# A change to a kernel

A Trainium2 kernel in raw Bass. Each change is traced through the code before it is run; then its result is given, and at the end why.

## The inputs

The reference program's inputs, by name, type and shape:

~~~text
x: float32 [4, 512, 128]
ctx_768: float32 [4, 32, 96]
L0_xattn_Wq: float32 [128, 128]
L0_xattn_bq: float32 [128]
L0_xattn_Wk: float32 [96, 128]
L0_xattn_bk: float32 [128]
L0_xattn_Wv: float32 [96, 128]
L0_xattn_bv: float32 [128]
L0_ffn_Wg: float32 [128, 8]
L0_ffn_alpha: float32 [8]
L0_ffn_ln_w: float32 [8, 128]
L0_ffn_ln_b: float32 [8, 128]
L0_ffn_fc1_w: float32 [8, 128, 512]
L0_ffn_fc1_b: float32 [8, 512]
L0_ffn_fc2_w: float32 [8, 512, 128]
L0_ffn_fc2_b: float32 [8, 128]
L1_xattn_Wq: float32 [128, 128]
L1_xattn_bq: float32 [128]
L1_xattn_Wk: float32 [96, 128]
L1_xattn_bk: float32 [128]
L1_xattn_Wv: float32 [96, 128]
L1_xattn_bv: float32 [128]
L1_xattn_Wo: float32 [128, 128]
L1_xattn_bo: float32 [128]
L1_ffn_rw1: float32 [128, 128]
L1_ffn_rb1: float32 [128]
L1_ffn_rw2: float32 [128, 8]
L1_ffn_rb2: float32 [8]
L1_ffn_we1: float32 [8, 128, 512]
L1_ffn_be1: float32 [8, 512]
L1_ffn_we2: float32 [8, 512, 128]
L1_ffn_be2: float32 [8, 128]
~~~

## The kernel

This version passes the check below. Parts that the changes do not touch are left out, as marked.

~~~python
from contextlib import ExitStack
import concourse.bass as bass
from concourse import mybir
F32 = mybir.dt.float32
BF16 = mybir.dt.bfloat16
I32 = mybir.dt.int32
U32 = mybir.dt.uint32
ALU = mybir.AluOpType
ACT = mybir.ActivationFunctionType
AX = mybir.AxisListType
P = 128
BATCHES, SEQ, D = 4, 512, 128
TB = SEQ // P
NT = BATCHES * TB
TOKENS = BATCHES * SEQ
KEYS, CTX = 32, 96
HEADS = 16
HD = D // HEADS
GROUP = P // KEYS
E, F = 8, 512
FC = F // P
TOP = 2
EPS = 1e-5
CLAMP = 10000.0
BIG = 3.4e38
REGION = TOKENS + P
PAD_ROW = E * REGION
FFN_TILES = (TOP * TOKENS + E * (P - 1)) // P
MAP = FFN_TILES + 1
W_ROW = D + 4
AT_DEST, AT_GATE = D, D + 1
NOWHERE = 1 << 20
UNROLL = 4
LOOPS = (FFN_TILES - 2) // UNROLL
assert FFN_TILES == 39 and LOOPS == 9
R_B1, R_LNW = {0: 0, 1: E * FC}, 2 * E * FC
R_LNB = R_LNW + E
R_RB1 = R_LNB + E
R_BV = R_RB1 + 1
R_BQ, R_BK = {1: R_BV + 1}, {1: R_BV + 2}
N_SMALL = R_BV + 3
R_BK[0], R_BQ[0] = N_SMALL, N_SMALL + 1
N_FIRST = 2
AT_B1, AT_B2, AT_NORM = F, F + FC, F + FC + D
W_TABLE = [AT_NORM + 2, AT_NORM]
STAGED = 4
def one(i):
    return bass.ds(i, 1)
def reached(j, n):
    return not isinstance(j, int) or j >= n
def build(nc, a, out, sent, contrib):
    with ExitStack() as ctx:
        def sb(name, shape, dt=F32):
            return ctx.enter_context(nc.sbuf_tensor(name, shape, dt))
        sems = {}
        def sem(name):
            if name not in sems:
                sems[name] = ctx.enter_context(nc.semaphore(name))
            return sems[name]
        bank = [ctx.enter_context(nc.psum_tensor(f"bank{i}", [P, 512], F32)) for i in range(8)]
        x_sb = sb("x_sb", [P, NT, D])
        ident = sb("ident", [P, P])
        ones_f = sb("ones_f", [P, P])
# ... lines 64 to 68 left out
        tile_no = sb("tile_no", [P, MAP])
        minus_half = sb("minus_half", [P, NT])
        zero_i = sb("zero_i", [P, 2], I32)
        pool_carrier = sb("pool_carrier", [P, UNROLL, 2], I32)
# ... lines 73 to 100 left out
        out_bias = sb("out_bias", [1, BATCHES, D])
        bn = sb("bn", [P, NT, 6])
        mv = sb("mv", [P, NT, 2])
        var_eps = sb("var_eps", [P, NT])
        rstd = sb("rstd", [P, NT])
        shift_a = sb("shift_a", [P, NT])
        z_a = sb("z_a", [P, TB, D])
        zT_a = sb("zT_a", [P, SEQ])
# ... lines 109 to 123 left out
        rest = sb("rest", [P, TB, E])
        best = sb("best", [P, TOP, TB])
        tied = sb("tied", [P, TB, E])
        key = sb("key", [P, TOP, TB])
        hot = sb("hot", [P, TOP, TB, E])
        picked = sb("picked", [P, TB, E], BF16)
        picked_now = sb("picked_now", [P, E])
        picked_before = sb("picked_before", [P, E], BF16)
        row_of = sb("row_of", [P, TB, E])
        spread = sb("spread", [P, TOP, TB, E])
        slot_f = sb("slot_f", [P, TOP, TB])
        slot = sb("slot", [P, BATCHES, TOP, TB], I32)
        gap = sb("gap", [P, TB])
        ratio = sb("ratio", [P, TB])
        total = sb("total", [P, TB])
        gate = sb("gate", [P, TOP, TB])
        alpha_hot = sb("alpha_hot", [P, TOP, TB, E])
        alpha_of = sb("alpha_of", [P, TOP, TB])
        row = sb("row", [P, NT, TOP, W_ROW])
        count = sb("count", [P, E])
        pad_at = sb("pad_at", [P, E], I32)
# ... lines 145 to 159 left out
        y_out = sb("y_out", [P, UNROLL, D])
        back = sb("back", [P, BATCHES, TOP, TB, D])
        max_all = sb("max_all", [P, NT, HEADS])
        max_clip = sb("max_clip", [P, NT, HEADS])
        nan_seen = sb("nan_seen", [P, NT])
        nan_junk = sb("nan_junk", [P, 2, HEADS * KEYS], BF16)
        nan_sum = sb("nan_sum", [P, 1])
# ... lines 167 to 180 left out
        SCALE = [float(D) ** -0.5, float(HD) ** -0.5]
        N_SMALL_DMAS = 10
        LOGITS = (6, 7)
        WEIGHED = (7, 1)
        block = ctx.enter_context(nc.Block())
        def steps(*stages):
            for step in range(BATCHES + max(lag for _, lag in stages)):
                for stage, lag in stages:
                    if 0 <= step - lag < BATCHES:
                        stage(step - lag)
        def nth(l, b):
            return l * BATCHES + b + 1
        def loads_before(l, u):
            return l * len(range(u, FFN_TILES, UNROLL))
        def vec(ap):
            return ap.rearrange("(o n) -> o n", o=1)
        @block.sync
        def _(sp):
# ... lines 199 to 228 left out
            for l in range(2):
                sp.wait_ge(sem("pad_known"), l + 1)
                for e in range(E):
                    r = sp.value_load(pad_at[0:1, e:e + 1], min_val=0, max_val=PAD_ROW - P)
                    sp.dma_start(sent[l][bass.ds(r, P), :], pad_tile[:, :]).then_inc(sem("pad_written"), 16)
                sp.wait_ge(sem("map_ready"), l + 1)
                sp.wait_ge(sem("pad_written"), 16 * (2 + E * (l + 1)))
                sp.wait_ge(sem("rows_sent"), 16 * TOP * NT * (l + 1))
                before = l * FFN_TILES
                def load(i, c):
                    j = UNROLL * i + c
                    if reached(j, UNROLL):
                        sp.wait_ge(sem("x_turned"), before + j - UNROLL + 1)
                        sp.wait_ge(sem("meta_ready"), before + j - UNROLL + 1)
                    r = sp.value_load(row_base[0:1, one(j)], min_val=0, max_val=PAD_ROW)
                    sp.dma_start(xs[:, c % UNROLL, :], sent[l][bass.ds(r, P), :]).then_inc(sem(f"xs_loaded_{c % UNROLL}"), 16)
# ... lines 245 to 261 left out
        def _(pool):
            g = nc.gpsimd
            def power_a(order, n0, n1):
                pool.wait_ge(sem("var_ready_a"), order)
                g.tensor_tensor(rstd[:, n0:n1], var_eps[:, n0:n1], minus_half[:, 0:n1 - n0], ALU.pow).then_inc(sem("rstd_ready_a"), 1)
            def power_r(l, b):
                k = TOP if l == 0 else 1
                pool.wait_ge(sem("var_ready_r"), nth(l, b))
                g.tensor_tensor(rstd_r[:, b, 0:k, :], var_r[:, b, 0:k, :], minus_half[:, 0:k * TB].rearrange("p (k t) -> p k t", k=k),
                                ALU.pow).then_inc(sem("rstd_ready_r"), 1)
# ... lines 272 to 290 left out
            g.iota(tile_no[:, :], pattern=[[1, MAP]], base=0, channel_multiplier=0, allow_small_or_imprecise_dtypes=True)
            power_a(2, TB, NT)
            g.affine_select(out=earlier[:, :], in_=earlier[:, :], compare_op=ALU.is_gt, fill=0.0, base=0,
                            pattern=[[1, P]], channel_multiplier=-1).then_inc(sem("consts_ready"), 1)
            g.iota(pad_tile[:, AT_DEST:AT_DEST + 1].bitcast(I32), pattern=[[0, 1]], base=NOWHERE,
                   channel_multiplier=0).then_inc(sem("pad_tile_ready"), 2)
            for k in range(TOP):
                g.iota(row[:, :, k, AT_DEST:AT_DEST + 1].bitcast(I32), pattern=[[P, NT], [0, 1]], base=k * TOKENS,
                       channel_multiplier=1)
            g.affine_select(out=head_mask[:, :], in_=head_mask[:, :], compare_op=ALU.is_ge, fill=0.0, base=0,
# ... lines 301 to 310 left out
            m.then_inc(sem("k_wide_ready"), 1)
            last_place = pool.to_reg(TOP * TOKENS - 1)
            def scatter_ffn(l):
                before = l * FFN_TILES
                def copy_meta(i, c):
                    j, s = UNROLL * i + c, c % UNROLL
                    pool.wait_ge(sem(f"xs_loaded_{s}"), 16 * (loads_before(l, s) + i + c // UNROLL + 1))
                    if reached(j, UNROLL):
                        pool.wait_ge(sem("y_gated"), before + j - UNROLL + 1)
                        pool.wait_ge(sem(f"y_sent_{s}"), 16 * (loads_before(l, s) + i + c // UNROLL))
                    g.tensor_tensor(meta[:, s, :].bitcast(I32), xs[:, s, AT_DEST:AT_DEST + 2].bitcast(I32), zero_i[:, :], ALU.add)\
                        .then_inc(sem("meta_ready"), 1)
                def send(i, c):
                    j, s = UNROLL * i + c, c % UNROLL
                    pool.wait_ge(sem("meta_ready"), before + j + 1)
                    pool.wait_ge(sem("y_gated"), before + j + 1)
                    g.tensor_tensor(pool_carrier[:, s, :], zero_i[:, :], zero_i[:, :], ALU.add)
                    pool.indirect_dma_start(
                        out=contrib[l], out_offset=bass.IndirectOffsetOnAxis(ap=meta[:, s, 0:1].bitcast(I32), axis=0),
                        in_=y_out[:, s, :], in_offset=None, bounds_check=last_place, oob_is_err=False)\
                        .then_inc(sem(f"y_sent_{s}"), 16)
                def body(i, c):
                    j = UNROLL * i + c
                    if not isinstance(j, int) or j + 1 < FFN_TILES:
                        copy_meta(i, c + 1)
                    send(i, c - 1)
# ... lines 337 to 345 left out
            def scatter_rows(l, b, t0, t1):
                pool.wait_ge(sem("slots_ready"), nth(l, b))
                pool.wait_ge(sem("rows_copied"), nth(l, b))
                pool.wait_ge(sem("rows_gated"), nth(l, b))
                for t in range(t0, t1):
                    for k in range(TOP):
                        pool.indirect_dma_start(
                            out=sent[l], out_offset=bass.IndirectOffsetOnAxis(ap=slot[:, b, k, t:t + 1], axis=0),
                            in_=row[:, TB * b + t, k, :], in_offset=None).then_inc(sem("rows_sent"), 16)
            def sum_back(l, b):
                pool.wait_ge(sem(f"back_{b}"), 16 * TOP * (l + 1))
                g.tensor_tensor(back[:, b, 0, :, :], back[:, b, 0, :, :], back[:, b, 1, :, :], ALU.add).then_inc(sem("back_summed"), 1)
            SPLIT = (TB - 1, TB // 2)
# ... lines 359 to 378 left out
        def _(pe):
            mm = nc.tensor.matmul
            def warm_up(n, dst):
                for _ in range(n):
                    mm(dst[:, :].rearrange("p (o q) -> p o q", o=4), nothing[:, :], nothing[:, :].unsqueeze(1).broadcast_to([P, 4, P]),
                       start=True, stop=True)
            def meanwhile(n, dst, lag):
                return (lambda b: warm_up(n, dst), lag)
            def keys(l, dst):
                mm(dst[:, 0:P], wk[l][:, :], ctxT[:, :], start=True, stop=True).then_inc(sem("k_ready"), 1)
            def values(l, dst):
                mm(dst[:, :].rearrange("p (b d) -> p b d", b=BATCHES), ones_f[0:1, :],
                   bias_row[0:1, l:l + 1, :].broadcast_to([1, BATCHES, D]), start=True, stop=False)
                for b in range(BATCHES):
                    m = mm(dst[:, D * b:D * (b + 1)], ctxT4[:, b, :, :].rearrange("c g k -> c (g k)"),
                           wv[l][:, :], start=False, stop=(b == BATCHES - 1))
                m.then_inc(sem("v_ready"), 1)
            def setup():
                pe.wait_ge(sem("nothing_ready"), 1)
                warm_up(6, bank[7])
                pe.wait_ge(sem("ident_ready"), 1)
                pe.wait_ge(sem("ctx_loaded"), 16)
                nc.tensor.transpose(bank[1][0:CTX, 0:P], ctx_sb[:, :], ident[:, :]).then_inc(sem("ctx_turned"), 1)
                warm_up(8, bank[7])
                pe.wait_ge(sem("first_loaded"), 16 * (N_FIRST + 1))
                nc.tensor.transpose(bank[0][:, 0:N_FIRST], first_rows[:, :], ident[0:N_FIRST, 0:N_FIRST]).then_inc(sem("cols_turned"), 1)
# ... lines 405 to 410 left out
            def turn(n, l, b, src, dst):
                pe.wait_ge(sem(f"z_ready_{n}"), nth(l, b))
                for t in range(TB):
                    m = nc.tensor.transpose(dst[:, P * t:P * (t + 1)], src[:, t, :], ident[:, :])
                m.then_inc(sem(f"z_turned_{n}"), 1)
            def turn_a0(b):
                turn("a", 0, b, z_a, bank[0])
            def project_q0(b):
                pe.wait_ge(sem("zT_copied_a"), nth(0, b))
                mm(bank[1][:, :], wq[0][:, :], zT_a[:, :], start=True, stop=True).then_inc(sem("q_done"), 1)
            def scores0(b):
                pe.wait_ge(sem("qT_copied"), nth(0, b))
                pe.wait_ge(sem("kT_ready"), 1)
                for t in range(TB):
                    m = mm(bank[2][:, KEYS * t:KEYS * (t + 1)], qT[:, b % 2, P * t:P * (t + 1)], kT[:, 0, KEYS * b:KEYS * (b + 1)],
                           start=True, stop=True)
                m.then_inc(sem("scores_done0"), 1)
            def turn_probs0(b):
                if b == 0:
                    pe.wait_ge(sem("v_wide_ready"), 1)
                pe.wait_ge(sem("probs_ready0"), b + 1)
                nc.tensor.transpose(bank[3][:, 0:P], shifted[:, :, :].rearrange("p t k -> p (t k)"), ident[:, :])\
                    .then_inc(sem("probs_turned0"), 1)
            def attend0(b):
                pe.wait_ge(sem("probsT_copied0"), b + 1)
                mm(bank[4][:, :], probsT[:, :], v_wide[:, b, :, :].rearrange("p t d -> p (t d)"), start=True, stop=True)\
                    .then_inc(sem("att_done"), 1)
            def turn_r(l, b):
                turn("r", l, b, z_r[:, b % 2, :, :], bank[5])
            def logits(l, b):
                pe.wait_ge(sem("zT_copied_r"), nth(l, b))
                if l == 0:
                    pe.wait_ge(sem("router_loaded0"), 16 * 2)
                feat, w = zT_r, wg
                if l == 1:
                    pe.wait_ge(sem("router_silu"), b + 1)
                    feat, w = hidT, rw2
                for t in range(TB):
                    m = mm(bank[LOGITS[l]][:, E * t:E * (t + 1)], feat[:, P * t:P * (t + 1)], w[:, :], start=True, stop=True)
                m.then_inc(sem("logits_done"), 1)
            def hidden1(b):
                pe.wait_ge(sem("zT_copied_r"), nth(1, b))
                mm(bank[0][:, :], rw1[:, :], zT_r[:, :], start=True, stop=True).then_inc(sem("router_hidden"), 1)
            def rank(l, b):
                pe.wait_ge(sem("picked_ready"), nth(l, b))
                pe.wait_ge(sem("consts_ready"), 1)
                rank = bank[6][:, 64:64 + TB * E]
                chosen = picked[:, :, :].rearrange("p t e -> p (t e)")
                mm(rank, earlier[:, :], chosen, start=True, stop=False)
                for s in range(1, TB):
                    mm(rank[:, E * s:], ones_b[:, :], chosen[:, 0:E * (TB - s)], start=False, stop=False)
                mm(rank.rearrange("p (t e) -> p t e", e=E), ones_b[:, :], picked_before[:, :].unsqueeze(1).broadcast_to([P, TB, E]),
                   start=False, stop=True).then_inc(sem("rank_done"), 1)
            def count_experts(l):
                pe.wait_ge(sem("picked_summed"), nth(l, BATCHES - 1))
                pe.wait_ge(sem("rank_read"), nth(l, BATCHES - 1))
                mm(bank[6][:, 0:E], ones_b[:, :], picked_before[:, :], start=True, stop=True).then_inc(sem("counts_done"), 1)
            def prepare(b):
                if b == 0:
                    pe.wait_ge(sem("attn_loaded1"), 16 * 4)
                    pe.wait_ge(sem("ctx_mean_ready"), 1)
                    pe.wait_ge(sem("small_loaded"), 16 * N_SMALL_DMAS)
                    mm(bank[5][:, P:P + BATCHES], wv[1][:, :], ctx_mean[:, :], start=True, stop=True)
                    keys(1, bank[5])
                    nc.tensor.transpose(bank[6][:, 0:N_SMALL], small_rows[:, :], ident[0:N_SMALL, 0:N_SMALL]).then_inc(sem("cols_turned"), 1)
            def finish_preparing():
                values(1, bank[0])
                for n in range(BATCHES):
                    m = mm(bank[1][0:1, D * n:D * (n + 1)], v_mean[:, n:n + 1], wo[:, :], start=True, stop=True)
                m.then_inc(sem("even_row_done"), 1)
            def ffn(l):
                before = l * FFN_TILES
                def turn_rows(i, c):
                    j, s = UNROLL * i + c, c % UNROLL
                    pe.wait_ge(sem(f"xs_loaded_{s}"), 16 * (loads_before(l, s) + i + c // UNROLL + 1))
                    if reached(j, 2):
                        pe.wait_ge(sem("xT_ready"), before + j - 1)
                    nc.tensor.transpose(bank[c % 2][:, 0:P], xs[:, s, 0:D], ident[:, :]).then_inc(sem("x_turned"), 1)
                def up(i, c):
                    j, h = UNROLL * i + c, c % 2
                    pe.wait_ge(sem("xT_ready"), before + j + 1)
                    pe.wait_ge(sem("staged"), before + j + 1)
                    if reached(j, 2):
                        pe.wait_ge(sem("hid_biased"), before + j - 1)
                    for f in range(FC):
                        m = mm(bank[2 + h][:, P * f:P * (f + 1)], staged[:, c % STAGED, P * f:P * (f + 1)], xT[:, h, :],
                               start=True, stop=True)
                    m.then_inc(sem("up_done"), 1)
                def down(i, c):
                    j, h = UNROLL * i + c, c % 2
                    e = pe.value_load(expert[0:1, one(j)], min_val=0, max_val=E - 1)
                    pe.wait_ge(sem("hid_ready"), before + j + 1)
                    if reached(j, 2):
                        pe.wait_ge(sem("y_biased"), before + j - 1)
                    for f in range(FC):
                        m = mm(bank[4 + h][:, 0:D], hid[:, h, P * f:P * (f + 1)],
                               w2[l][:, one(e), f, :].rearrange("p o d -> p (o d)"), start=(f == 0), stop=(f == FC - 1))
                    m.then_inc(sem("down_done"), 1)
                def body(i, c):
                    j = UNROLL * i + c
                    if not isinstance(j, int) or j + 1 < FFN_TILES:
                        turn_rows(i, c + 1)
                    if not isinstance(j, int) or j < FFN_TILES:
                        up(i, c)
                    if reached(j, 1):
                        down(i, c - 1)
                turn_rows(0, 0)
                for j in range(UNROLL + 1):
                    body(0, j)
                with pe.Fori(1, LOOPS) as i:
                    for c in range(1, UNROLL + 1):
                        body(i, c)
                for j in range(UNROLL * LOOPS + 1, FFN_TILES + 1):
                    body(LOOPS, j - UNROLL * LOOPS)
            def turn_a1(b):
                turn("a", 1, b, z_a, bank[0])
            def project_q1(b):
                pe.wait_ge(sem("zT_copied_a"), nth(1, b))
                mm(bank[0][:, :], wq[1][:, :], zT_a[:, :], start=True, stop=True).then_inc(sem("q_done"), 1)
            def scores1(n):
                b, t = divmod(n, TB)
                if n >= 2:
                    pe.wait_ge(sem("nan_seen"), n - 1)
                pe.wait_ge(sem("qT_copied"), nth(1, b))
                pe.wait_ge(sem("k_wide_ready"), 1)
                mm(bank[2 + n % 2][:, :], qT[:, b % 2, P * t:P * (t + 1)], k_wide[:, b, :, :].rearrange("p h k -> p (h k)"),
                   start=True, stop=True).then_inc(sem("scores_done1"), 1)
            def turn_probs1(n):
                pe.wait_ge(sem("exp_done1"), n + 1)
                for c in range(TB):
                    m = nc.tensor.transpose(bank[4 + n % 2][:, P * c:P * (c + 1)],
                                            sc[:, n % 2, GROUP * c:GROUP * (c + 1), :].rearrange("p h k -> p (h k)"), ident[:, :])
                m.then_inc(sem("p_turned1"), 1)
            def weigh(n):
                pe.wait_ge(sem("pT_copied1"), n + 1)
                if n >= 2:
                    pe.wait_ge(sem("att_ready1"), n - 1)
                w = GROUP * (HD + 1)
                for c in range(TB):
                    m = mm(bank[WEIGHED[n % 2]][:, w * c:w * (c + 1)], pT[:, n % 2, P * c:P * (c + 1)],
                           v_head[:, n // TB, GROUP * c:GROUP * (c + 1), :].rearrange("p h d -> p (h d)"), start=True, stop=True)
                m.then_inc(sem("weighed1"), 1)
            def turn_att1(b):
                pe.wait_ge(sem("att_ready1"), TB * (b + 1))
                if b >= 1:
                    pe.wait_ge(sem("attT_copied1"), b)
                for t in range(TB):
                    m = nc.tensor.transpose(bank[6][:, P * t:P * (t + 1)], att[:, b % 2, t, :], ident[:, :])
                m.then_inc(sem("att_turned1"), 1)
            def attention1():
                pe.wait_ge(sem("v_head_ready"), 2)
                turn_a1(0)
                warm_up(2, bank[2])
                project_q1(0)
                warm_up(2, bank[2])
                scores1(0)
                scores1(1)
                warm_up(8, bank[7])
                for n in range(NT):
                    b, t = divmod(n, TB)
                    if n + 2 < NT:
                        scores1(n + 2)
                    else:
                        pe.wait_ge(sem("nan_seen"), n + 1)
                        warm_up(6, bank[2 + n % 2])
                    if n >= 1:
                        weigh(n - 1)
                    if t == 0 and b + 1 < BATCHES:
                        turn_a1(b + 1)
                    if t == 1 and b + 1 < BATCHES:
                        project_q1(b + 1)
                    turn_probs1(n)
                    if t == 2 and b >= 1:
                        turn_att1(b - 1)
                pe.wait_ge(sem("nan_seen"), NT)
                mm(bank[0][:, 0:NT], ones_f[:, :], nan_seen[:, :], start=True, stop=True).then_inc(sem("nan_summed"), 1)
                weigh(NT - 1)
                warm_up(6, bank[2])
                output1(0)
                turn_att1(BATCHES - 1)
            def output1(b):
                pe.wait_ge(sem("out_bias_ready"), 1)
                pe.wait_ge(sem("att_kept1"), b + 1)
                out = bank[4 - b % 2]
                mm(out[:, :].rearrange("p (t d) -> p t d", t=TB), ones_f[0:1, :], out_bias[0:1, b:b + 1, :].broadcast_to([1, TB, D]),
                   start=True, stop=False)
                for t in range(TB):
                    m = mm(out[:, D * t:D * (t + 1)], attT[:, b, t, :], wo[:, :], start=False, stop=(t == TB - 1))
                m.then_inc(sem("att_done"), 1)
            setup()
            idle = bank[7]
            steps((turn_probs0, 1), meanwhile(2, idle, 1),
                  (attend0, 1),
                  (lambda b: turn_r(0, b), 2),
                  (lambda b: logits(0, b), 2), meanwhile(2, idle, 2),
                  (turn_a0, 0),
                  (project_q0, 0), meanwhile(5, idle, 2),
                  (lambda b: rank(0, b), 2), meanwhile(2, idle, 0),
                  (scores0, 0),
                  (prepare, 1), meanwhile(8, idle, 1))
            count_experts(0)
            finish_preparing()
            pe.wait_ge(sem("v_head_ready"), 2)
            pe.wait_ge(sem("even_row_ready"), 1)
            pe.wait_ge(sem("w2_loaded0"), 16 * 2)
            warm_up(14, bank[2])
            ffn(0)
            pe.wait_ge(sem("back_summed"), 1)
            warm_up(10, bank[2])
            attention1()
            pe.wait_ge(sem("router_loaded1"), 16 * 3)
            idle = bank[2]
            output1(1)
            warm_up(5, idle)
            output1(2)
            warm_up(2, idle)
            steps((lambda b: turn_r(1, b), 0), meanwhile(2, idle, 0),
                  (lambda b: rank(1, b), 1),
                  (lambda b: output1(3) if b == 1 else None, 0),
                  (hidden1, 0), meanwhile(3, idle, 0),
                  (lambda b: logits(1, b), 0), meanwhile(4, idle, 0))
            count_experts(1)
            pe.wait_ge(sem("w2_loaded1"), 16 * 2)
            pe.wait_ge(sem("map_ready"), 2)
            warm_up(14, bank[2])
            ffn(1)
        @block.scalar
        def _(act):
            s = nc.scalar
            first = [(R_BK[0], 1, vec(a["L0_xattn_bk"])), (R_BQ[0], 1, vec(a["L0_xattn_bq"]))]
            for r, n, src in first:
                act.dma_start(first_rows[r - R_BK[0]:r - R_BK[0] + n, :], src).then_inc(sem("first_loaded"), 16)
            act.dma_start(bias_row[0:1, 0, :], vec(a["L0_xattn_bv"])).then_inc(sem("first_loaded"), 16)
            act.wait_ge(sem("ident_ready"), 1)
            s.activation(act_start[:, :], ident[:, 0:1], ACT.Exp)
            def normalise_a0(b):
                act.wait_ge(sem("shift_ready_a"), 1 if b == 0 else 2)
                for t in range(TB):
                    n = TB * b + t
                    m = s.activation(z_a[:, t, :], x_sb[:, n, :], ACT.Identity, scale=rstd[:, n:n + 1], bias=shift_a[:, n:n + 1])
                m.then_inc(sem("z_ready_a"), 1)
            def spread_v_wide(b):
                if b > 0:
                    return
                act.wait_ge(sem("v_cleared"), 1)
                act.wait_ge(sem("v_ready"), 1)
                for r in range(GROUP):
                    p = slice(KEYS * r, KEYS * (r + 1))
                    m = s.copy(v_wide[p, :, r, :], bank[3][p, :].rearrange("p (b d) -> p b d", b=BATCHES))
                m.then_inc(sem("v_wide_ready"), 1)
            def spread_v_head():
                act.wait_ge(sem("v_cleared"), 2)
                act.wait_ge(sem("v_ready"), 2)
                for r in range(GROUP):
                    p = slice(KEYS * r, KEYS * (r + 1))
                    m = s.copy(v_head[p, :, r::GROUP, 0:HD], bank[0][p, :].rearrange("p (b h d) -> p b h d", b=BATCHES, d=HD)[:, :, r::GROUP, :])
                m.then_inc(sem("v_head_ready"), 1)
            def copy_zT(n, l, b, dst, src):
                act.wait_ge(sem(f"z_turned_{n}"), nth(l, b))
                s.copy(dst[:, :], src[:, :]).then_inc(sem(f"zT_copied_{n}"), 1)
            def add_bq(l, b):
                act.wait_ge(sem("q_done"), nth(l, b))
                s.activation(qT[:, b % 2, :], bank[1 - l][:, :], ACT.Identity, bias=col[:, R_BQ[l]:R_BQ[l] + 1]).then_inc(sem("qT_copied"), 1)
            def exp0(b):
                act.wait_ge(sem("shifted0"), b + 1)
                s.activation(shifted[:, :, :], shifted[:, :, :], ACT.Exp).then_inc(sem("exp_done0"), 1)
            def copy_probsT0(b):
                act.wait_ge(sem("probs_turned0"), b + 1)
                s.copy(probsT[:, :], bank[3][:, 0:P]).then_inc(sem("probsT_copied0"), 1)
            def copy_rows(l, b):
                act.wait_ge(sem("z_ready_r"), nth(l, b))
                for t in range(TB):
                    n = TB * b + t
                    if l == 0:
                        m = s.activation(row[:, n, :, 0:D], x_sb[:, n:n + 1, :].broadcast_to([P, TOP, D]), ACT.Identity,
                                         bias=shift_r[:, b, t:t + 1], scale=rstd_r[:, b, 1, t:t + 1])
                    else:
                        m = s.copy(row[:, n, :, 0:D], z_r[:, b % 2, t:t + 1, :].broadcast_to([P, TOP, D]))
                m.then_inc(sem("rows_copied"), 1)
            def silu1(b):
                act.wait_ge(sem("router_hidden"), b + 1)
                s.activation(hidT[:, :], bank[0][:, :], ACT.Silu, bias=col[:, R_RB1:R_RB1 + 1]).then_inc(sem("router_silu"), 1)
            def ratio_of(l, b):
                act.wait_ge(sem("gap_ready"), nth(l, b))
                s.activation(ratio[:, :], gap[:, :], ACT.Exp).then_inc(sem("ratio_ready"), 1)
            def ffn(l):
                before = l * FFN_TILES
                func = [ACT.Gelu_apprx_tanh, ACT.Silu][l]
                def copy_xT(i, c):
                    j, h = UNROLL * i + c, c % 2
                    act.wait_ge(sem("x_turned"), before + j + 1)
                    if reached(j, 2):
                        act.wait_ge(sem("up_done"), before + j - 1)
                    if l == 0:
                        act.wait_ge(sem("staged"), before + j + 1)
                        m = s.activation(xT[:, h, :], bank[h][:, 0:P], ACT.Identity, scale=staged[:, c % STAGED, AT_NORM:AT_NORM + 1],
                                         bias=staged[:, c % STAGED, AT_NORM + 1:AT_NORM + 2])
                    else:
                        m = s.copy(xT[:, h, :], bank[h][:, 0:P])
                    m.then_inc(sem("xT_ready"), 1)
                def activate(i, c):
                    j, h = UNROLL * i + c, c % 2
                    act.wait_ge(sem("hid_biased"), before + j + 1)
                    s.activation(hid[:, h, :], hid[:, h, :], func).then_inc(sem("hid_ready"), 1)
                def apply_gate(i, c):
                    j, q = UNROLL * i + c, c % UNROLL
                    act.wait_ge(sem("y_biased"), before + j + 1)
                    act.wait_ge(sem("meta_ready"), before + j + 1)
                    if reached(j, UNROLL):
                        act.wait_ge(sem(f"y_sent_{q}"), 16 * (loads_before(l, q) + i + c // UNROLL))
                    s.activation(y_out[:, q, :], y_raw[:, c % 2, :], ACT.Copy, scale=meta[:, q, 1:2]).then_inc(sem("y_gated"), 1)
                def body(i, c):
                    j = UNROLL * i + c
                    if not isinstance(j, int) or j + 1 < FFN_TILES:
                        copy_xT(i, c + 1)
                    if not isinstance(j, int) or j < FFN_TILES:
                        activate(i, c)
                    if reached(j, 1):
                        apply_gate(i, c - 1)
                copy_xT(0, 0)
                for j in range(UNROLL + 1):
                    body(0, j)
                with act.Fori(1, LOOPS) as i:
                    for c in range(1, UNROLL + 1):
                        body(i, c)
                for j in range(UNROLL * LOOPS + 1, FFN_TILES + 1):
                    body(LOOPS, j - UNROLL * LOOPS)
            def load_back(l):
                for u in range(UNROLL):
                    act.wait_ge(sem(f"y_sent_{u}"), 16 * loads_before(l + 1, u))
                for b in range(BATCHES):
                    src = contrib[l][TOKENS + b * SEQ:TOKENS + (b + 1) * SEQ, :]
                    act.dma_start(back[:, b, 1, :, :], src.rearrange("(t p) d -> p t d", p=P)).then_inc(sem(f"back_{b}"), 16)
            def find_nan(n):
                act.wait_ge(sem("clipped1"), n + 1)
                if n >= 2:
                    act.wait_ge(sem("nan_seen"), n - 1)
                s.activation(nan_junk[:, n % 2, :], bank[2 + n % 2][:, :], ACT.Tanh, accum_out=nan_seen[:, n:n + 1])\
                    .then_inc(sem("nan_seen"), 1)
            def copy_pT(n):
                act.wait_ge(sem("p_turned1"), n + 1)
                s.copy(pT[:, n % 2, :], bank[4 + n % 2][:, :]).then_inc(sem("pT_copied1"), 1)
            def copy_attT(b):
                act.wait_ge(sem("att_turned1"), b + 1)
                s.copy(attT[:, b, :, :].rearrange("p t q -> p (t q)"), bank[6][:, :]).then_inc(sem("attT_copied1"), 1)
            def attention1():
                s.activation(act_start[:, :], ident[:, 0:1], ACT.Exp)
                copy_zT("a", 1, 0, zT_a, bank[0])
                add_bq(1, 0)
                for n in range(NT):
                    b, t = divmod(n, TB)
                    find_nan(n)
                    if n >= 1:
                        copy_pT(n - 1)
                    act.wait_ge(sem("shift_done1"), n + 1)
                    s.activation(sc[:, n % 2, :, :], sc[:, n % 2, :, :], ACT.Exp).then_inc(sem("exp_done1"), 1)
                    if t == 0 and b + 1 < BATCHES:
                        copy_zT("a", 1, b + 1, zT_a, bank[0])
                    if t == 1 and b + 1 < BATCHES:
                        add_bq(1, b + 1)
                    if t == 3 and b >= 1:
                        copy_attT(b - 1)
                copy_pT(NT - 1)
                copy_attT(BATCHES - 1)
            act.wait_ge(sem("cols_ready"), 1)
            normalise_a0(0)
            steps((copy_probsT0, 1),
                  (lambda b: copy_zT("r", 0, b, zT_r, bank[5]), 2),
                  (lambda b: copy_zT("a", 0, b, zT_a, bank[0]), 0),
                  (lambda b: copy_rows(0, b), 2),
                  (lambda b: add_bq(0, b), 0),
                  (spread_v_wide, 0),
                  (lambda b: ratio_of(0, b), 2),
                  (exp0, 0),
                  (lambda b: normalise_a0(b + 1) if b + 1 < BATCHES else None, 0))
            spread_v_head()
            ffn(0)
            load_back(0)
            attention1()
            steps((lambda b: copy_zT("r", 1, b, zT_r, bank[5]), 0), (lambda b: ratio_of(1, b), 1), (silu1, 0),
                  (lambda b: copy_rows(1, b), 0))
            ffn(1)
            load_back(1)
        @block.vector
        def _(dve):
            v = nc.vector
            dve_steps = [0]
            def then_wait(m):
                dve_steps[0] += 1
                m.then_inc(sem("dve_step"), 1)
                dve.wait_ge(sem("dve_step"), dve_steps[0])
            def per_tile(ap, n):
                return ap.unsqueeze(2).broadcast_to([P, TB, n])
            def stats_a(l, n0, n1):
                for n in range(n0, n1):
                    m = v.bn_stats(bn[:, n, :], x_sb[:, n, :])
                then_wait(m)
                for n in range(n0, n1):
                    m = v.bn_aggr(mv[:, n, :], bn[:, n, :])
                then_wait(m)
                v.tensor_scalar(var_eps[:, n0:n1], mv[:, n0:n1, 1], EPS, None, ALU.add).then_inc(sem("var_ready_a"), 1)
            def normalise_a(l, b, powers):
                dve.wait_ge(sem("rstd_ready_a"), powers)
                for t in range(TB):
                    n = TB * b + t
                    m = v.tensor_scalar(z_a[:, t, :], x_sb[:, n, :], mv[:, n, 0:1], rstd[:, n:n + 1], ALU.subtract, ALU.mult)
                m.then_inc(sem("z_ready_a"), 1)
            def setup():
                v.memset(nothing[:, :], 0.0).then_inc(sem("nothing_ready"), 1)
                dve.wait_ge(sem("ctx_turned"), 1)
                v.tensor_copy(ctxT[:, :], bank[1][0:CTX, 0:P]).then_inc(sem("ctxT_ready"), 1)
                v.tensor_copy(ctxT4[:, :, :, :], bank[1][0:CTX, 0:P].rearrange("c (b k) -> c b k", b=BATCHES)
                              .unsqueeze(2).broadcast_to([CTX, BATCHES, GROUP, KEYS])).then_inc(sem("ctxT_ready"), 1)
                dve.wait_ge(sem("x_first"), 16)
                stats_a(0, 0, TB)
                dve.wait_ge(sem("ctxT_ready"), 2)
                then_wait(v.tensor_reduce(ctx_mean[:, :], ctxT[:, :].rearrange("c (b k) -> c b k", b=BATCHES), AX.X, ALU.add))
                v.tensor_scalar(ctx_mean[:, :], ctx_mean[:, :], 1.0 / KEYS, None, ALU.mult).then_inc(sem("ctx_mean_ready"), 1)
                dve.wait_ge(sem("cols_turned"), 1)
                v.tensor_copy(col[:, N_SMALL:], bank[0][:, 0:N_FIRST]).then_inc(sem("cols_ready"), 1)
                shift_a0(0, TB, 1)
                dve.wait_ge(sem("k_ready"), 1)
                dve.wait_ge(sem("cols_ready"), 1)
                v.tensor_scalar(kT[:, 0, :], bank[2][:, 0:P], col[:, R_BK[0]:R_BK[0] + 1], SCALE[0], ALU.add, ALU.mult)\
                    .then_inc(sem("kT_ready"), 1)
# ... lines 836 to 852 left out
            def finish_preparing():
                dve.wait_ge(sem("even_row_done"), 1)
                v.tensor_copy(even_row[:, :, :], bank[1][0:1, :].rearrange("o (b d) -> o b d", b=BATCHES)).then_inc(sem("even_row_ready"), 1)
            def stats_rest(b):
                if b == 0:
                    dve.wait_ge(sem("x_rest"), 16)
                    stats_a(0, TB, NT)
            def shift_a0(n0, n1, powers):
                dve.wait_ge(sem("rstd_ready_a"), powers)
                v.scalar_tensor_tensor(out=shift_a[:, n0:n1], in0=mv[:, n0:n1, 0], scalar=-1.0, in1=rstd[:, n0:n1],
                                       op0=ALU.mult, op1=ALU.mult).then_inc(sem("shift_ready_a"), 1)
            def shift_scores0(b):
                dve.wait_ge(sem("scores_done0"), b + 1)
                scores = bank[2][:, 0:TB * KEYS].rearrange("p (t k) -> p t k", k=KEYS)
                then_wait(v.tensor_reduce(top_score[:, :], scores, AX.X, ALU.max))
                v.tensor_tensor(shifted[:, :, :], scores, per_tile(top_score[:, :], KEYS), ALU.subtract).then_inc(sem("shifted0"), 1)
            def normalise_probs0(b):
                dve.wait_ge(sem("exp_done0"), b + 1)
                then_wait(v.tensor_reduce(prob_sum[:, :], shifted[:, :, :], AX.X, ALU.add))
                then_wait(v.reciprocal(prob_scale[:, :], prob_sum[:, :]))
                v.tensor_tensor(shifted[:, :, :], shifted[:, :, :], per_tile(prob_scale[:, :], KEYS), ALU.mult).then_inc(sem("probs_ready0"), 1)
# ... lines 874 to 888 left out
            def normalise_r(l, b):
                dve.wait_ge(sem("rstd_ready_r"), nth(l, b))
                if l == 0:
                    v.scalar_tensor_tensor(out=shift_r[:, b, :], in0=mv_r[:, b, :, 0], scalar=-1.0, in1=rstd_r[:, b, 1, :],
                                           op0=ALU.mult, op1=ALU.mult)
                elif b >= 2:
                    dve.wait_ge(sem("rows_copied"), nth(1, b - 2))
                for t in range(TB):
                    m = v.tensor_scalar(z_r[:, b % 2, t, :], x_sb[:, TB * b + t, :], mv_r[:, b, t, 0:1], rstd_r[:, b, 0, t:t + 1],
                                        ALU.subtract, ALU.mult)
                m.then_inc(sem("z_ready_r"), 1)
            def add_normalised1(b):
                mine = x_sb[:, TB * b:TB * (b + 1), :]
                dve.wait_ge(sem("rows_copied"), nth(1, b))
                v.tensor_tensor(mine, mine, row[:, TB * b:TB * (b + 1), 0, 0:D], ALU.add).then_inc(sem("z_added1"), 1)
            def pick(l, b):
# ... lines 905 to 912 left out
                src = logit
                for k in range(TOP):
                    then_wait(v.tensor_reduce(best[:, k, :], src[:, :, :], AX.X, ALU.max))
                    then_wait(v.tensor_tensor(tied[:, :, :], src[:, :, :], per_tile(best[:, k, :], E), ALU.is_equal))
# ... lines 917 to 925 left out
            def place(l, b):
                alphas = alpha[:, :].unsqueeze(1).broadcast_to([P, TOP * TB, E])
                if l == 0:
                    v.tensor_tensor(alpha_hot[:, :, :, :].rearrange("p k t e -> p (k t) e"), hot[:, :, :, :].rearrange("p k t e -> p (k t) e"),
# ... lines 930 to 936 left out
                dve.wait_ge(sem("rank_read"), nth(l, b))
                m = v.tensor_tensor(spread[:, :, :, :], hot[:, :, :, :], row_of[:, :, :].unsqueeze(1).broadcast_to([P, TOP, TB, E]), ALU.mult)
                dve.wait_ge(sem("ratio_ready"), nth(l, b))
                then_wait(v.tensor_scalar(total[:, :], ratio[:, :], 1.0, None, ALU.add))
# ... lines 941 to 956 left out
            def map_tiles(l):
# ... lines 958 to 973 left out
                v.tensor_scalar(row_base[:, :], first_f[:, :], float(P), float(PAD_ROW), ALU.mult, ALU.min)
                v.tensor_scalar(expert[:, :], expert_f[:, :], float(E - 1), None, ALU.min).then_inc(sem("map_ready"), 1)
                dve.wait_ge(sem("map_ready"), l + 1)
            def ffn(l):
                before = l * FFN_TILES
                def stage(i, c):
                    j = UNROLL * i + c
                    e = dve.value_load(expert[0:1, one(UNROLL * i + c)], min_val=0, max_val=E - 1)
                    if reached(j, STAGED):
                        dve.wait_ge(sem("y_biased"), before + j - STAGED + 1)
                    v.tensor_copy(staged[:, c % STAGED, 0:W_TABLE[l]], table[l][:, one(e), :].rearrange("p o f -> p (o f)")).then_inc(sem("staged"), 1)
                def add_b1(i, c):
                    j, h = UNROLL * i + c, c % 2
                    dve.wait_ge(sem("up_done"), before + j + 1)
                    dve.wait_ge(sem("staged"), before + j + 1)
                    if reached(j, 2):
                        dve.wait_ge(sem("down_done"), before + j - 1)
                    v.tensor_tensor(hid[:, h, :].rearrange("p (f q) -> p f q", f=FC), bank[2 + h][:, :].rearrange("p (f q) -> p f q", f=FC),
                                    staged[:, c % STAGED, AT_B1:AT_B2].unsqueeze(2).broadcast_to([P, FC, P]), ALU.add)\
                        .then_inc(sem("hid_biased"), 1)
                def add_b2(i, c):
                    j, h = UNROLL * i + c, c % 2
                    dve.wait_ge(sem("down_done"), before + j + 1)
                    if reached(j, 2):
                        dve.wait_ge(sem("y_gated"), before + j - 1)
                    v.tensor_tensor(y_raw[:, h, :], bank[4 + h][:, 0:D], staged[:, c % STAGED, AT_B2:AT_NORM], ALU.add)\
                        .then_inc(sem("y_biased"), 1)
                def body(i, c):
                    j = UNROLL * i + c
                    if not isinstance(j, int) or j < FFN_TILES:
                        add_b1(i, c)
                    if not isinstance(j, int) or j + 2 < FFN_TILES:
                        stage(i, c + 2)
                    if reached(j, 1):
                        add_b2(i, c - 1)
                stage(0, 0)
                stage(0, 1)
                for j in range(UNROLL + 1):
                    body(0, j)
                with dve.Fori(1, LOOPS) as i:
                    for c in range(1, UNROLL + 1):
                        body(i, c)
                for j in range(UNROLL * LOOPS + 1, FFN_TILES + 1):
                    body(LOOPS, j - UNROLL * LOOPS)
            def add_back(l, b):
                mine = x_sb[:, TB * b:TB * (b + 1), :]
                dve.wait_ge(sem("back_summed"), nth(l, b))
                if l == 1:
                    dve.wait_ge(sem("z_added1"), b + 1)
                v.tensor_tensor(mine, mine, back[:, b, 0, :, :], ALU.add).then_inc(sem("added"), 1)
            def residual1(b):
                add_back(0, b)
                dve.wait_ge(sem("added"), nth(0, b))
                stats_a(1, TB * b, TB * (b + 1))
            def attention1():
                for n in range(NT + 3):
                    h = n % 2
                    b, t = divmod(n, TB)
                    if n >= 3:
                        divide(n - 3)
                    if n < NT:
                        scores = bank[2 + h][:, :].rearrange("p (h k) -> p h k", k=KEYS)
                        dve.wait_ge(sem("scores_done1"), n + 1)
# ... lines 1037 to 1049 left out
                        if n < BATCHES - 2:
                            residual1(n + 2)
                    if n == NT:
                        guard_against_nan()
                        keep_att1(0)
            def divide(n):
                dve.wait_ge(sem("weighed1"), n + 1)
                got = bank[WEIGHED[n % 2]][:, 0:HEADS * (HD + 1)].rearrange("p (h d) -> p h d", d=HD + 1)
                then_wait(v.reciprocal(head_scale[:, n % 2, :], got[:, :, HD]))
                v.tensor_tensor(att[:, n // TB % 2, n % TB, :].rearrange("p (h d) -> p h d", d=HD), got[:, :, 0:HD],
                                head_scale[:, n % 2, :].unsqueeze(2).broadcast_to([P, HEADS, HD]), ALU.mult).then_inc(sem("att_ready1"), 1)
            def guard_against_nan():
                dve.wait_ge(sem("nan_summed"), 1)
                then_wait(v.tensor_reduce(nan_sum[:, :], bank[0][:, 0:NT], AX.X, ALU.add))
                then_wait(v.tensor_tensor(all_numbers[:, :], nan_sum[:, :], nan_sum[:, :], ALU.is_equal))
                v.tensor_scalar(keep_bits[:, :], all_numbers[:, :], -1.0, None, ALU.mult)
                then_wait(v.tensor_scalar(guard[:, :], all_numbers[:, :], -1.0, 1.0, ALU.mult, ALU.add))
                dve.wait_ge(sem("even_row_ready"), 1)
                v.scalar_tensor_tensor(out=out_bias[:, :, :], in0=even_row[:, :, :], scalar=guard[0:1, 0:1],
                                       in1=bias_row[0:1, 2:3, :].broadcast_to([1, BATCHES, D]), op0=ALU.mult, op1=ALU.add)\
                    .then_inc(sem("out_bias_ready"), 1)
            def keep_att1(b):
                dve.wait_ge(sem("attT_copied1"), b + 1)
                mine = attT[:, b, :, :].rearrange("p t q -> p (t q)").bitcast(I32)
                v.tensor_tensor(mine, mine, keep_bits[:, :].broadcast_to([P, SEQ]), ALU.bitwise_and).then_inc(sem("att_kept1"), 1)
# ... lines 1075 to 1077 left out
            steps((normalise_probs0, 1),
                  (lambda b: normalise_r(0, b), 2),
                  (stats_rest, 0),
                  (lambda b: shift_a0(TB, NT, 2) if b == 0 else None, 0),
                  (lambda b: add_attention(0, b), 1),
                  (lambda b: pick(0, b), 2),
# ... lines 1084 to 1116 left out
_INS = ['x', 'ctx_768', 'L0_xattn_Wq', 'L0_xattn_bq', 'L0_xattn_Wk', 'L0_xattn_bk', 'L0_xattn_Wv', 'L0_xattn_bv',
# ... lines 1118 to 1121 left out
def kernel(**inputs):
# ... lines 1123 to 1128 left out
    for name in _INS:
        arr = _np.ascontiguousarray(inputs[name])
        arrays[f"in_{name}"] = arr
        aps[name] = nc.dram_tensor(f"in_{name}", arr.shape, _mybir.dt.from_np(arr.dtype), kind="ExternalInput").ap()
    out = nc.dram_tensor("out_0", (BATCHES, SEQ, D), F32, kind="ExternalOutput").ap()
    sent = [nc.dram_tensor(f"sent{l}", (PAD_ROW + P, W_ROW), F32, kind="Internal").ap() for l in range(2)]
    contrib = [nc.dram_tensor(f"contrib{l}", (TOP * TOKENS, D), F32, kind="Internal").ap() for l in range(2)]
# ... lines 1136 to 1139 left out
~~~

## The check

Each version is built for the chip and then run in the instruction-level simulator with its race detector on. The run must end, and the outputs must be finite and agree with the reference within bounds. A version can fail by a data race, a semaphore race, a deadlock, NaN or inf, wrong values, a read of memory that it has not written, or a refusal by the build. The simulator fills memory that was never written with NaN and refuses most reads of bytes that still belong to an earlier tile.

## Change 1, to the kernel above

~~~diff
--- before.py
+++ after.py
@@ -631,8 +631,8 @@
                   (lambda b: logits(1, b), 0), meanwhile(4, idle, 0))
             count_experts(1)
             pe.wait_ge(sem("w2_loaded1"), 16 * 2)
-            pe.wait_ge(sem("map_ready"), 2)
-            warm_up(14, bank[2])
+            pe.wait_ge(sem("rows_sent"), 16 * (2 * TOP * NT - 3))
+            warm_up(12, bank[2])
             ffn(1)
         @block.scalar
         def _(act):
~~~

### Trace

1. The diff has one hunk, in the tensor queue's tail before `ffn(1)`.
   - Removed: `pe.wait_ge(sem("map_ready"), 2)`.
   - Added: `pe.wait_ge(sem("rows_sent"), 16 * (2 * TOP * NT - 3))`.
   - `warm_up(14, bank[2])` becomes `warm_up(12, bank[2])`. It touches PSUM bank 2 and the tile `nothing`.

2. Removed wait: what did it guard? `map_ready` follows the DVE writes of `row_base` and `expert`. PE reads `expert` only in `down`, where `pe.value_load(expert[0:1, one(j)], ...)` stands before the wait on `hid_ready`. Could that load read layer 0's map?
   - In `ffn(1)`, `before` = 39.
   - The queue runs `turn_rows(0, 0)`, then `body(0, 0)` = `turn_rows(0, 1)`, `up(0, 0)`.
   - `body(0, 1)` = `turn_rows(0, 2)`, `up(0, 1)`, `down(0, 0)`.
   - `up(0, 0)` holds `pe.wait_ge(sem("staged"), before + j + 1)`, that is 40.
   - DVE's 40th `staged` increment comes from `stage(0, 0)` of `ffn(1)`. `map_tiles` ends with `dve.wait_ge(sem("map_ready"), l + 1)` and `stage` itself loads `expert`, so the map is written by then.
   - The first `down` is behind that wait on the PE queue. Later trips (j = 20, j = 38) read the same finished map. This closes.

3. Does the earlier start of `turn_rows(0, 0)` matter? It waits for `xs_loaded_0` at 16 * (10 + 0 + 0 + 1) = 176, since `loads_before(1, 0)` is `len(range(0, 39, 4))` = 10. The SP load that raises it comes after `sp.wait_ge(sem("map_ready"), l + 1)` and `sp.wait_ge(sem("rows_sent"), 16 * TOP * NT * (l + 1))` = 1024. The rows in `xs` are therefore complete before PE reads them. This closes on that SP wait.

4. Warm-up: can bank 2 still have another reader when the twelve matmuls run? The last printed reader in attention is `find_nan(14)` on ACT, and PE passed `pe.wait_ge(sem("nan_seen"), NT)` inside `attention1`. The `meanwhile(2, idle, 0)` entries with `idle = bank[2]` already write it after that. Later `up(0, 0)` writes it from the same queue, and PSUM writes of matmuls land in issue order. Two fewer matmuls remove no semaphore increment. This closes.

5. Can the new wait hang? With TOP = 2 and NT = 16 there are 32 scatters per layer and 64 in all, so the final value is 1024. The target is 16 * 61 = 976. The layer 1 scatters need `slots_ready`, `rows_copied` and `rows_gated`; the PE work they visibly rest on, `logits(1, 3)` and `rank(1, 3)`, is issued before this wait. It is reachable, so no deadlock appears.

6. Which increments meet 976? The producers are in `scatter_rows`: for each t and k, `pool.indirect_dma_start(...)` ends with `.then_inc(sem("rows_sent"), 16)`.
   - Batch 0 of layer 1 brings transfers 33 to 40, batch 1 41 to 48, batch 2 49 to 56, batch 3 57 to 64.
   - The waits stand before the t loop, and none stands between two transfers. `scatter_rows` does not wait for a preceding batch's transfers either.
   - 976 is transfer 61, inside batch 3, with 62, 63 and 64 free to be in flight beside it.

7. Does the Pool queue make the 61st completion one definite transfer? The Trainium skill on DMA says transfers through one queue are not ordered in completion, that a transfer's sixteen engine increments arrive separately, and that two in flight on one semaphore can let an intermediate threshold pass before the earlier one has landed. So 976 can be made of 58 whole transfers plus parts of the last ones, or of any 61 of 64. No line closes this.

8. Is some existing wait equally loose? SP's wait is 512 or 1024: 512 covers all of layer 0, and layer 1's transfers come only after the first FFN's results. 1024 is the total. `y_sent_{s}` and `xs_loaded_{s}` are split per slot, with a reuse wait before the next transfer on that slot. `back_{b}` is per batch. The new wait is the only printed partial count with later increments outstanding on the same semaphore.

9. Does harmless use excuse it? PE reads nothing from `sent`, so the values stay right by steps 2 and 3. The wait's release is still met by different increments, which is a race on the semaphore irrespective of the data. `SPLIT` and its calls are partly left out, but the printed body of `scatter_rows` already puts several transfers in flight.

10. Weighing: map, banks and progress all close. The remaining fault is the partial `rows_sent` threshold. The forecast is a semaphore race report at that wait; a pass would need the detector to treat the Pool transfers as completing in order.

Verdict before the run: it fails with a semaphore race (chance of passing: 17 in 100).

### Result

The version failed with a semaphore race.

~~~text
SemaphoreRace: PE (I-2654) waits for semaphore $116 rows_sent >= 976, which can be met by Pool (I-1060) (incremented it to 528), Pool (I-1063) (incremented it to 544), Pool (I-1066) (incremented it to 560), Pool (I-1069) (incremented it to 576), Pool (I-1077) (incremented it to 592), Pool (I-1080) (incremented it to 608), Pool (I-1083) (incremented it to 624), Pool (I-1086) (incremented it to 640), Pool (I-1092) (incremented it to 656), Pool (I-1095) (incremented it to 672), Pool (I-1098) (incremented it to 688), Pool (I-1101) (incremented it to 704), Pool (I-1107) (incremented it to 720), Pool (I-1110) (incremented it to 736), Pool (I-1113) (incremented it to 752), Pool (I-1116) (incremented it to 768), Pool (I-1122) (incremented it to 784), Pool (I-1125) (incremented it to 800), Pool (I-1128) (incremented it to 816), Pool (I-1131) (incremented it to 832), Pool (I-1137) (incremented it 
~~~

## Trying a fix

Steps 6 and 7 found it: PE's `rows_sent >= 976` is the partial target `16 * (2 * TOP * NT - 3)`, and Pool's listed increments, from 528 upward, are layer 1's scatters. The message is cut after 832. The repair must count all 64 transfers, hence 1024.

~~~diff
--- before.py
+++ after.py
@@ -632,5 +632,5 @@
             count_experts(1)
             pe.wait_ge(sem("w2_loaded1"), 16 * 2)
-            pe.wait_ge(sem("rows_sent"), 16 * (2 * TOP * NT - 3))
+            pe.wait_ge(sem("rows_sent"), 16 * TOP * NT * 2)
             warm_up(12, bank[2])
             ffn(1)
~~~

At 1024 every scatter's increment is needed and none is left over, as in SP's existing wait for layer 1, so the order of completion no longer matters. No printed scatter depends on PE work behind this wait, so a deadlock is unlikely. The remaining risk is the dropped `map_ready` wait, but `up(0, 0)` waits for `staged` at 40 before the first `expert` load. A second fault therefore looks improbable. Chance of passing: 95 in 100.

The patched version passed the check.

The pass confirms that waiting for the full total removes the race, and that dropping the `map_ready` wait and two warm-up matmuls hides no second fault from the check; the patched version was not run on a chip. The patch removes the reported race and keeps the change's form. Counting all 64 transfers was not the only possible repair, as the try's "must" suggests: a count of 976 is also sound where the last three scatters are ordered after the completion of the first 61. It gives up the release of PE with three scatters outstanding. No other printed wait needs the same repair.

## Why change 1 failed

A transfer that a wait does not count is safe when it is ordered after the wait, or after the increments that the wait counted. The last three scatters are ordered after neither. The Trainium skill on DMA adds that completions are not ordered by queue and that an intermediate count does not tell which bytes landed.

Here only the checker objects: after the wait PE runs `warm_up(12, bank[2])`, and its reads of `xs` wait for `xs_loaded_*`, raised by SP loads behind SP's own full wait. The kernel at the top has no printed PE wait on `rows_sent`, only SP's full totals.

The trace in hindsight. The forecast was right, for the right cause; steps 6 and 7 decided it.

Step 7 is false in "any 61 of 64": layer 0's 32 transfers are all in, as SP's wait at 512 in step 8 shows, so in whole transfers it is 32 plus any 29 of layer 1's 32.

Step 8 is false in "the only printed partial count with later increments outstanding": `pe.wait_ge(sem("back_summed"), 1)` is also one, though its increments come from Pool compute instructions.

Step 2 rests on left-out lines for the order of `map_tiles(1)` before `ffn(1)` on the vector queue. The failing result settles step 9's doubt: the check objects although no data depends on the wait. The patched version's pass agrees with steps 2 to 5 that the rest of the change holds under the check.

To carry over. When a change adds a wait or alters its threshold, check that each increment which the wait does not count is ordered after the wait, or after the increments that it counts. DMAs issued on one queue do not give that order by themselves. Make the check even if the wait guards no data.
